# Moving a PSUM evacuation from the Vector to the Scalar engine in `messages`, and splitting the dense `gru` multiply between GpSimd and Vector

A Trainium2 kernel in raw Bass, reviewed for correctness before it was run.

## The reference

~~~python
import numpy as np
import jax
import jax.numpy as jnp
def _softmax(x, axis=-1):
    return jax.nn.softmax(x, axis=axis)
def _gelu(x):
    return jax.nn.gelu(x, approximate=True)
def _silu(x):
    return jax.nn.silu(x)
def _sigmoid(x):
    return jax.nn.sigmoid(x)
def _layernorm(x, axis=-1, eps=1e-05):
    m = jnp.mean(x, axis=axis, keepdims=True)
    v = jnp.var(x, axis=axis, keepdims=True)
    return (x - m) / jnp.sqrt(v + eps)
def _scatter_add(tgt, idx, src, axis=0):
    return tgt.at[idx].add(src)
def _segment_sum(src, seg, n):
    return jax.ops.segment_sum(src, seg, n)
kernel_name = 'mk_gnn_preln_d4_gnn_r64_c1bc0d'
def setup_inputs(seed: int=0):
    np.random.seed(seed)
    _w = jnp.asarray
    def _rec_inputs():
        import jax
        import jax.numpy as jnp
        _gk = jax.random.key(seed)
        x = -0.000202 + 1 * jax.random.normal(jax.random.fold_in(_gk, 1), (100000, 128), jnp.float32)
        src = jax.random.randint(jax.random.fold_in(_gk, 2), (25000,), 0, 100000, jnp.int32)
        dst = jnp.minimum((100000 * jax.random.uniform(jax.random.fold_in(_gk, 3), (25000,)) ** 2.0).astype(jnp.int32), 99999)
        _o = jnp.argsort(dst, stable=True)
        src = src[_o]
        dst = dst[_o]
        edge_attr_128 = -8.16379e-05 + 0.999858 * jax.random.normal(jax.random.fold_in(_gk, 12), (25000, 128), jnp.float32)
        edge_type_9 = jax.random.randint(jax.random.fold_in(_gk, 14), (25000,), 0, 9, jnp.int32)
        return (x, src, dst, edge_attr_128, edge_type_9)
    x, src, dst, edge_attr_128, edge_type_9 = _rec_inputs()
    def _L0_gnn_setup():
        import jax, jax.numpy as jnp
        import numpy as np
        N_NODES = 50000
        N_EDGES = 25000
        D_IN = 128
        D_HID = 128
        D_OUT = 128
        def _sage_mean(h, src, dst, inv_deg, W_neigh, W_self, b_self):
            neigh_sum = jax.ops.segment_sum(h[src], dst, num_segments=h.shape[0])
            h_neigh = neigh_sum * inv_deg
            return h @ W_self.T + b_self + h_neigh @ W_neigh.T
        key = jax.random.key(seed)
        ks = jax.random.split(key, 12)
        s = 0.05
        return {'x': jax.random.normal(ks[0], (N_NODES, D_IN), jnp.float32), 'src': jax.random.randint(ks[1], (N_EDGES,), 0, N_NODES), 'dst': jax.random.randint(ks[2], (N_EDGES,), 0, N_NODES), 'W_neigh1': jax.random.normal(ks[3], (D_HID, D_IN), jnp.float32) * s, 'W_self1': jax.random.normal(ks[4], (D_HID, D_IN), jnp.float32) * s, 'b_self1': jnp.zeros((D_HID,), jnp.float32), 'W_neigh2': jax.random.normal(ks[5], (D_HID, D_HID), jnp.float32) * s, 'W_self2': jax.random.normal(ks[6], (D_HID, D_HID), jnp.float32) * s, 'b_self2': jnp.zeros((D_HID,), jnp.float32), 'W_neigh3': jax.random.normal(ks[7], (D_OUT, D_HID), jnp.float32) * s, 'W_self3': jax.random.normal(ks[8], (D_OUT, D_HID), jnp.float32) * s, 'b_self3': jnp.zeros((D_OUT,), jnp.float32)}
    _L0_gnn_all = _L0_gnn_setup()
    _L0_gnn_in = {k: v for k, v in _L0_gnn_all.items() if k in ('W_neigh1', 'W_self1', 'b_self1', 'W_neigh2', 'W_self2', 'b_self2', 'W_neigh3', 'W_self3', 'b_self3')}
    del _L0_gnn_all
    def _L1_gnn_setup():
        import jax, jax.numpy as jnp
        import numpy as np
        N, E, DIN, DOUT = (100000, 12500, 128, 128)
        BN_EPS = 1e-05
        def _mean_agg(msg, seg_ids, n):
            summed = jax.ops.segment_sum(msg, seg_ids, num_segments=n)
            cnt = jax.ops.segment_sum(jnp.ones((msg.shape[0],), msg.dtype), seg_ids, num_segments=n)
            return summed / jnp.maximum(cnt, 1.0)[:, None]
        key = jax.random.key(seed)
        ks = jax.random.split(key, 10)
        node_embs = jax.random.normal(ks[0], (N, DIN), jnp.float32)
        edge_embs = jax.random.normal(ks[1], (E, DIN), jnp.float32)
        src = jax.random.randint(ks[2], (E,), 0, N, jnp.int32)
        dst = jax.random.randint(ks[3], (E,), 0, N, jnp.int32)
        s = 1.0 / np.sqrt(DIN)
        W_O = jax.random.uniform(ks[4], (DOUT, DIN), jnp.float32, -s, s)
        b_O = jax.random.uniform(ks[5], (DOUT,), jnp.float32, -s, s)
        W_I = jax.random.uniform(ks[6], (DOUT, DIN), jnp.float32, -s, s)
        b_I = jax.random.uniform(ks[7], (DOUT,), jnp.float32, -s, s)
        W_S = jax.random.uniform(ks[8], (DOUT, DIN), jnp.float32, -s, s)
        b_S = jax.random.uniform(ks[9], (DOUT,), jnp.float32, -s, s)
        gamma = jnp.ones((DOUT,), jnp.float32)
        beta = jnp.zeros((DOUT,), jnp.float32)
        return dict(node_embs=node_embs, edge_embs=edge_embs, src=src, dst=dst, W_O=W_O, b_O=b_O, W_I=W_I, b_I=b_I, W_S=W_S, b_S=b_S, gamma=gamma, beta=beta)
    _L1_gnn_all = _L1_gnn_setup()
    _L1_gnn_in = {k: v for k, v in _L1_gnn_all.items() if k in ('W_O', 'b_O', 'W_I', 'b_I', 'W_S', 'b_S', 'gamma', 'beta')}
    del _L1_gnn_all
    def _L2_gnn_setup():
        import jax, jax.numpy as jnp
        import numpy as np
        NUM_EDGE_TYPES = 8
        HIDDEN = 128
        N_NODES = 50000
        N_EDGES = 9375
        def _gru_cell(x, h, W_ih, W_hh, b_ih, b_hh):
            H = h.shape[-1]
            gi = x @ W_ih.T + b_ih
            gh = h @ W_hh.T + b_hh
            i_r, i_z, i_n = (gi[:, :H], gi[:, H:2 * H], gi[:, 2 * H:])
            h_r, h_z, h_n = (gh[:, :H], gh[:, H:2 * H], gh[:, 2 * H:])
            r = jax.nn.sigmoid(i_r + h_r)
            z = jax.nn.sigmoid(i_z + h_z)
            n = jnp.tanh(i_n + r * h_n)
            return (1.0 - z) * n + z * h
        key = jax.random.key(seed)
        ks = jax.random.split(key, 10)
        H = HIDDEN
        h = jax.random.normal(ks[0], (N_NODES, H), dtype=jnp.float32)
        edge_index = jax.random.randint(ks[1], (2, N_EDGES), 0, N_NODES, dtype=jnp.int32)
        edge_type = jax.random.randint(ks[2], (N_EDGES,), 0, NUM_EDGE_TYPES + 1, dtype=jnp.int32)
        s = 1.0 / np.sqrt(H)
        W_msg = jax.random.uniform(ks[3], (H, H), jnp.float32, -s, s)
        b_msg = jax.random.uniform(ks[4], (H,), jnp.float32, -s, s)
        edge_embed = jax.random.normal(ks[5], (NUM_EDGE_TYPES + 1, H), dtype=jnp.float32)
        W_ih = jax.random.uniform(ks[6], (3 * H, H), jnp.float32, -s, s)
        W_hh = jax.random.uniform(ks[7], (3 * H, H), jnp.float32, -s, s)
        b_ih = jax.random.uniform(ks[8], (3 * H,), jnp.float32, -s, s)
        b_hh = jax.random.uniform(ks[9], (3 * H,), jnp.float32, -s, s)
        return {'h': h, 'edge_index': edge_index, 'edge_type': edge_type, 'num_nodes': N_NODES, 'W_msg': W_msg, 'b_msg': b_msg, 'edge_embed': edge_embed, 'W_ih': W_ih, 'W_hh': W_hh, 'b_ih': b_ih, 'b_hh': b_hh}
    _L2_gnn_all = _L2_gnn_setup()
    _L2_gnn_in = {k: v for k, v in _L2_gnn_all.items() if k in ('W_msg', 'b_msg', 'edge_embed', 'W_ih', 'W_hh', 'b_ih', 'b_hh')}
    del _L2_gnn_all
    def _L3_gnn_setup():
        import jax, jax.numpy as jnp
        import numpy as np
        N = 100000
        E = 25000
        D = 128
        key = jax.random.key(seed)
        k1, k2, k3, k4 = jax.random.split(key, 4)
        features = jax.random.normal(k1, (N, D), dtype=jnp.float32)
        W = jax.random.normal(k2, (D, D), dtype=jnp.float32) / np.sqrt(D).astype(np.float32)
        b = jax.random.normal(k3, (D,), dtype=jnp.float32) * 0.01
        edge_index = jax.random.randint(k4, (2, E), 0, N, dtype=jnp.int64)
        return {'features': features, 'W': W, 'b': b, 'edge_index': edge_index}
    _L3_gnn_all = _L3_gnn_setup()
    _L3_gnn_in = {k: v for k, v in _L3_gnn_all.items() if k in ('W', 'b')}
    del _L3_gnn_all
    return {'x': x, 'src': src, 'dst': dst, 'edge_attr_128': edge_attr_128, 'edge_type_9': edge_type_9, 'L0_gnn_W_neigh1': _L0_gnn_in['W_neigh1'], 'L0_gnn_W_self1': _L0_gnn_in['W_self1'], 'L0_gnn_b_self1': _L0_gnn_in['b_self1'], 'L0_gnn_W_neigh2': _L0_gnn_in['W_neigh2'], 'L0_gnn_W_self2': _L0_gnn_in['W_self2'], 'L0_gnn_b_self2': _L0_gnn_in['b_self2'], 'L0_gnn_W_neigh3': _L0_gnn_in['W_neigh3'], 'L0_gnn_W_self3': _L0_gnn_in['W_self3'], 'L0_gnn_b_self3': _L0_gnn_in['b_self3'], 'L1_gnn_W_O': _L1_gnn_in['W_O'], 'L1_gnn_b_O': _L1_gnn_in['b_O'], 'L1_gnn_W_I': _L1_gnn_in['W_I'], 'L1_gnn_b_I': _L1_gnn_in['b_I'], 'L1_gnn_W_S': _L1_gnn_in['W_S'], 'L1_gnn_b_S': _L1_gnn_in['b_S'], 'L1_gnn_gamma': _L1_gnn_in['gamma'], 'L1_gnn_beta': _L1_gnn_in['beta'], 'L2_gnn_W_msg': _L2_gnn_in['W_msg'], 'L2_gnn_b_msg': _L2_gnn_in['b_msg'], 'L2_gnn_edge_embed': _L2_gnn_in['edge_embed'], 'L2_gnn_W_ih': _L2_gnn_in['W_ih'], 'L2_gnn_W_hh': _L2_gnn_in['W_hh'], 'L2_gnn_b_ih': _L2_gnn_in['b_ih'], 'L2_gnn_b_hh': _L2_gnn_in['b_hh'], 'L3_gnn_W': _L3_gnn_in['W'], 'L3_gnn_b': _L3_gnn_in['b']}
def reference(x, src, dst, edge_attr_128, edge_type_9, L0_gnn_W_neigh1, L0_gnn_W_self1, L0_gnn_b_self1, L0_gnn_W_neigh2, L0_gnn_W_self2, L0_gnn_b_self2, L0_gnn_W_neigh3, L0_gnn_W_self3, L0_gnn_b_self3, L1_gnn_W_O, L1_gnn_b_O, L1_gnn_W_I, L1_gnn_b_I, L1_gnn_W_S, L1_gnn_b_S, L1_gnn_gamma, L1_gnn_beta, L2_gnn_W_msg, L2_gnn_b_msg, L2_gnn_edge_embed, L2_gnn_W_ih, L2_gnn_W_hh, L2_gnn_b_ih, L2_gnn_b_hh, L3_gnn_W, L3_gnn_b):
    import jax
    import jax.numpy as jnp
    def _L0_gnn_ref(x, src, dst, W_neigh1, W_self1, b_self1, W_neigh2, W_self2, b_self2, W_neigh3, W_self3, b_self3):
        import jax, jax.numpy as jnp
        import numpy as np
        N_NODES = 50000
        N_EDGES = 25000
        D_IN = 128
        D_HID = 128
        D_OUT = 128
        def _sage_mean(h, src, dst, inv_deg, W_neigh, W_self, b_self):
            neigh_sum = jax.ops.segment_sum(h[src], dst, num_segments=h.shape[0])
            h_neigh = neigh_sum * inv_deg
            return h @ W_self.T + b_self + h_neigh @ W_neigh.T
        n = x.shape[0]
        deg = jax.ops.segment_sum(jnp.ones((src.shape[0],), x.dtype), dst, num_segments=n)
        inv_deg = (1.0 / jnp.maximum(deg, 1.0))[:, None]
        h = jax.nn.relu(_sage_mean(x, src, dst, inv_deg, W_neigh1, W_self1, b_self1))
        h = jax.nn.relu(_sage_mean(h, src, dst, inv_deg, W_neigh2, W_self2, b_self2))
        h = _sage_mean(h, src, dst, inv_deg, W_neigh3, W_self3, b_self3)
        return h
    def _L1_gnn_ref(node_embs, edge_embs, src, dst, W_O, b_O, W_I, b_I, W_S, b_S, gamma, beta):
        import jax, jax.numpy as jnp
        import numpy as np
        N, E, DIN, DOUT = (100000, 12500, 128, 128)
        BN_EPS = 1e-05
        def _mean_agg(msg, seg_ids, n):
            summed = jax.ops.segment_sum(msg, seg_ids, num_segments=n)
            cnt = jax.ops.segment_sum(jnp.ones((msg.shape[0],), msg.dtype), seg_ids, num_segments=n)
            return summed / jnp.maximum(cnt, 1.0)[:, None]
        n = node_embs.shape[0]
        ho = _mean_agg(node_embs[src] - edge_embs, dst, n)
        hi = _mean_agg(node_embs[dst] - edge_embs, src, n)
        h = (ho @ W_O.T + b_O + hi @ W_I.T + b_I + node_embs @ W_S.T + b_S) / 3.0
        mu = jnp.mean(h, axis=0)
        var = jnp.mean(jnp.square(h - mu), axis=0)
        return (h - mu) / jnp.sqrt(var + BN_EPS) * gamma + beta
    def _L2_gnn_ref(h, edge_index, edge_type, num_nodes, W_msg, b_msg, edge_embed, W_ih, W_hh, b_ih, b_hh):
        import jax, jax.numpy as jnp
        import numpy as np
        NUM_EDGE_TYPES = 8
        HIDDEN = 128
        N_NODES = 50000
        N_EDGES = 9375
        def _gru_cell(x, h, W_ih, W_hh, b_ih, b_hh):
            H = h.shape[-1]
            gi = x @ W_ih.T + b_ih
            gh = h @ W_hh.T + b_hh
            i_r, i_z, i_n = (gi[:, :H], gi[:, H:2 * H], gi[:, 2 * H:])
            h_r, h_z, h_n = (gh[:, :H], gh[:, H:2 * H], gh[:, 2 * H:])
            r = jax.nn.sigmoid(i_r + h_r)
            z = jax.nn.sigmoid(i_z + h_z)
            n = jnp.tanh(i_n + r * h_n)
            return (1.0 - z) * n + z * h
        src = edge_index[0]
        dst = edge_index[1]
        src_h = h[src] @ W_msg.T + b_msg
        emb = edge_embed[jnp.clip(edge_type, 0, NUM_EDGE_TYPES)]
        msg = src_h + emb
        messages = jax.ops.segment_sum(msg, dst, num_segments=num_nodes)
        h_new = _gru_cell(messages, h[:num_nodes], W_ih, W_hh, b_ih, b_hh)
        result = jnp.zeros_like(h).at[:num_nodes].set(h_new)
        return result
    def _L3_gnn_ref(features, W, b, edge_index):
        import jax, jax.numpy as jnp
        import numpy as np
        N = 100000
        E = 25000
        D = 128
        n = features.shape[0]
        h = features @ W.T + b
        src, dst = (edge_index[0], edge_index[1])
        msgs = jnp.take(h, dst, axis=0)
        agg = jax.ops.segment_sum(msgs, src, num_segments=n)
        deg = jax.ops.segment_sum(jnp.ones((src.shape[0],), h.dtype), src, num_segments=n)
        return jnp.where(deg[:, None] > 0, agg / deg[:, None], jnp.zeros_like(agg))
    edge_index = jnp.stack([src, dst])
    h = jnp.maximum(_layernorm(x, axis=-1), 0.0)
    x = x + _L0_gnn_ref(h, src, dst, L0_gnn_W_neigh1, L0_gnn_W_self1, L0_gnn_b_self1, L0_gnn_W_neigh2, L0_gnn_W_self2, L0_gnn_b_self2, L0_gnn_W_neigh3, L0_gnn_W_self3, L0_gnn_b_self3)
    h = jnp.maximum(_layernorm(x, axis=-1), 0.0)
    x = x + _L1_gnn_ref(h, edge_attr_128, src, dst, L1_gnn_W_O, L1_gnn_b_O, L1_gnn_W_I, L1_gnn_b_I, L1_gnn_W_S, L1_gnn_b_S, L1_gnn_gamma, L1_gnn_beta)
    h = jnp.maximum(_layernorm(x, axis=-1), 0.0)
    x = x + _L2_gnn_ref(h, edge_index, edge_type_9, 100000, L2_gnn_W_msg, L2_gnn_b_msg, L2_gnn_edge_embed, L2_gnn_W_ih, L2_gnn_W_hh, L2_gnn_b_ih, L2_gnn_b_hh)
    h = jnp.maximum(_layernorm(x, axis=-1), 0.0)
    x = x + _L3_gnn_ref(h, L3_gnn_W, L3_gnn_b, edge_index)
    return x
_drawn_inputs = setup_inputs
def setup_inputs(seed=0):
    import zlib
    import numpy as np
    out = dict(_drawn_inputs(seed))
    spreads = {'L0_gnn_b_self1': (0.0, 0.505),
     'L0_gnn_b_self2': (0.0, 0.1),
     'L0_gnn_b_self3': (0.0, 0.1),
     'L1_gnn_gamma': (1.0, 0.2),
     'L1_gnn_beta': (0.0, 0.1)}
    factors = {'L1_gnn_b_O': 64.0,
     'L1_gnn_b_I': 64.0,
     'L1_gnn_b_S': 64.0,
     'L2_gnn_b_msg': 8.0,
     'L2_gnn_b_ih': 3.559,
     'L2_gnn_b_hh': 6.217,
     'L3_gnn_b': 21.45}
    for name, (base, spread) in spreads.items():
        noise = np.random.default_rng([zlib.crc32(name.encode()), seed]).standard_normal(out[name].shape)
        drawn = base * np.exp(spread * noise) if base else spread * noise
        out[name] = jnp.asarray(drawn.astype(out[name].dtype))
    for name, factor in factors.items():
        out[name] = (out[name] * factor).astype(out[name].dtype)
    return out
~~~

## The kernel before

This version passed the check below.

Parts that the change does not touch are left out, as marked.

~~~python
from contextlib import ExitStack
import concourse.bass as bass
from concourse import mybir
F32 = mybir.dt.float32
BF16 = mybir.dt.bfloat16
I32 = mybir.dt.int32
ALU = mybir.AluOpType
ACT = mybir.ActivationFunctionType
AX = mybir.AxisListType
D = 128
TILE = 4
ROWS = TILE * 128
EP = 125
EG = TILE * EP
LN_EPS = 1e-5
TYPES = 9
CHUNKS = 4
class Steps:
    def __init__(self, eng, sem, base):
        self.eng, self.sem, self.value = eng, sem, base
    def did(self, instruction):
        instruction.then_inc(self.sem, 1)
        self.value = self.value + 1
    def wait(self):
        self.eng.wait_ge(self.sem, self.value)
def sweep(eng, first, n, last, body, unroll=4, back=3, ahead=3, special=1):
    together(eng, [(first, n, last, special, body)], unroll, back, ahead)
def together(eng, parts, unroll=4, back=3, ahead=3):
    start = unroll * -(-(back + 1) // unroll)
    end = start + unroll * max(0, min((n - special - ahead - start) // unroll for _, n, _, special, _ in parts))
    def step(i):
        for first, n, last, _, body in parts:
            if first <= i <= last:
                body(i, i % unroll, lambda g: 0 <= g < n)
    for i in range(min(p[0] for p in parts), start):
        step(i)
    if end > start:
        with eng.Fori(start // unroll, end // unroll) as k:
            for u in range(unroll):
                for _, _, _, _, body in parts:
                    body(k * unroll + u, u, lambda g: True)
    for i in range(end, max(p[2] for p in parts) + 1):
        step(i)
def slot_value(g, s, slots=4):
    return (g - s) * (16 // slots) + 16
class Net:
    def __init__(self, nc, ctx, N, E):
        self.nc, self.ctx, self.N, self.E = nc, ctx, N, E
    def sb(self, name, shape, dt=F32):
        return self.ctx.enter_context(self.nc.sbuf_tensor(name, shape, dt))
    def sem(self, name):
        return self.ctx.enter_context(self.nc.semaphore(name))
# ... lines 53 to 57 left out
def load_weights(nc, m, a):
# ... lines 59 to 85 left out
    raw = early.enter_context(nc.sbuf_tensor("weights_raw", [128, len(mats), D], F32))
    bmsg = early.enter_context(nc.sbuf_tensor("bmsg_rows", [TYPES, D], F32))
    rest = [early.enter_context(nc.sbuf_tensor(f"embed_rest{k}", [TYPES, D], F32)) for k in range(3)]
    piece = [early.enter_context(nc.sbuf_tensor(f"embed_part{k}", [TYPES, D], BF16)) for k in range(3)]
    ids = early.enter_context(nc.sbuf_tensor("ids", [TYPES, 1], F32))
# ... lines 91 to 142 left out
class Phase:
    def __init__(self, m, name):
        self.m, self.name, self.stack, self.used = m, name, ExitStack(), []
    def sb(self, name, shape, dt=F32):
        return self.stack.enter_context(self.m.nc.sbuf_tensor(f"{self.name}_{name}", shape, dt))
    def slots(self, name, shape, dt=F32, count=4):
        return [self.sb(f"{name}_{k}", shape, dt) for k in range(count)]
    def sem(self, name):
        self.used.append(self.m.nc.alloc_semaphore(f"{self.name}_{name}"))
# ... lines 152 to 180 left out
class DenseFirst:
    def __init__(self, nc, m, a, P, first_group, n):
        N = m.N
# ... lines 184 to 207 left out
        FIRST, LAST = -3, n + 2
# ... lines 209 to 231 left out
        def vector(dve):
            def body(i, u, has):
                p, q = u % 2, (u + 1) % 2
                if has(i + 1) or has(i - 2):
                    dve.wait_ge(s_sd, i + 2)
                    if has(i - 4):
                        dve.wait_ge(s_n2, i - 3)
                    nc.vector.reciprocal(rs[q][:], sd[q][:]).then_inc(s_dv, 1)
                    dve.wait_ge(s_dv, 2 * (i + 2) + 1)
                    nc.vector.scalar_tensor_tensor(nb[q][:], mv[q][:, :, 0], -1.0, rs[q][:], ALU.mult, ALU.mult).then_inc(s_dv, 1)
                    dve.wait_ge(s_dv, 2 * (i + 2) + 2)
                if has(i + 1):
# ... lines 244 to 272 left out
            def setup():
                nc.vector.memset(mv[0][:], 1.0).then_inc(s_dv, 1)
                nc.vector.memset(mv[1][:], 1.0).then_inc(s_dv, 1)
                dve.wait_ge(s_dv, 2)
            setup()
            return FIRST + 1, n, LAST, 1, body
        def scalar(act):
# ... lines 280 to 282 left out
            def body(i, u, has):
# ... lines 284 to 312 left out
                if has(i - 1) or has(i + 2):
                    act.wait_ge(s_mv, 2 * (i + 3))
                    nc.scalar.activation(sd[p][:], mv[p][:, :, 1], ACT.Sqrt, bias=m.col["eps"]).then_inc(s_sd, 1)
            return FIRST + 1, n, LAST, 1, body
        def gpsimd(pool):
# ... lines 318 to 403 left out
def order_edges(nc, m, a):
    E = m.E
    T = E // EP
    n = T // TILE
    SPAN = E // EP
    PIECE = E // 5
    COPIES = 10
    tables = {k: nc.dram_tensor("sorted_" + k, [E, 1], I32, kind="Internal").ap() for k in ("dst", "src", "edge_type_9")}
    m.edge = {k: t.rearrange("e o -> (e o)") for k, t in tables.items()}
    m.edge["ea"] = nc.dram_tensor("sorted_edge_attr", [E, D], F32, kind="Internal").ap()
    m.ea_copied = 16 * COPIES
    m.s_ea = m.nc.alloc_semaphore("edge_attr_copied")
# ... lines 416 to 522 left out
def edges_setup(nc, m, a):
    N, E = m.N, m.E
    T = E // EP
    TC = T // 2
    LOW = 256
    NH = -(-N // LOW)
    BIG = float(1 << 22)
# ... lines 530 to 548 left out
    m.VT = nc.dram_tensor("values", [T * 128, D], F32, kind="Internal").ap()
    m.XD = nc.dram_tensor("x_of_dst", [E, D], F32, kind="Internal").ap()
    m.H1 = nc.dram_tensor("h1_of_dst", [E, D], F32, kind="Internal").ap()
    m.LT = nc.dram_tensor("leaving_values", [E, D], F32, kind="Internal").ap()
    m.TB1 = nc.dram_tensor("layer1_rows", [2 * E, D], F32, kind="Internal").ap()
    m.TB2 = nc.dram_tensor("layer2_rows", [2 * E, D], F32, kind="Internal").ap()
    m.HDa = nc.dram_tensor("hidden_a", [T // TILE * 128, EG], F32, kind="Internal").ap()
    m.HDb = nc.dram_tensor("hidden_b", [T // TILE * 128, EG], F32, kind="Internal").ap()
    m.KD = nc.dram_tensor("keys_dst", [T, EP], F32, kind="Internal").ap()
    m.KS = nc.dram_tensor("keys_src", [T, EP], F32, kind="Internal").ap()
    m.KT = nc.dram_tensor("keys_type", [T, EP], F32, kind="Internal").ap()
    NODES = nc.dram_tensor("degree_and_position", [LOW * NH, 2], F32, kind="Internal").ap()
    keep = ExitStack()
    def sb(name, shape, dt=F32):
        return keep.enter_context(nc.sbuf_tensor("es_" + name, shape, dt))
# ... lines 564 to 595 left out
    V_MASKS = 30
    ccr = [sb(f"ccr{c}", [TC, EP]) for c in range(2)]
    c_pos = [sb(f"c_pos{k}", [EP, TILE]) for k in range(4)]
    with nc.Block() as block:
# ... lines 600 to 637 left out
        def _(dve):
# ... lines 639 to 666 left out
            for c in range(2):
                nc.vector.tensor_scalar(corr[c][:], ish[c][:], pq[c][:, 0:1], None, ALU.mult).then_inc(s_v, 1)
                nc.vector.tensor_scalar(corr2[c][:], ist[c][:], pq[c][:, 1:2], None, ALU.mult).then_inc(s_v, 1)
            dve.wait_ge(s_v, 36)
            for c in range(2):
# ... lines 672 to 683 left out
            nc.vector.tensor_copy(m.i_dst[:], cdst[:]).then_inc(s_v, 1)
            nc.vector.tensor_scalar(m.i_src2[:], csrc[:], 2.0, None, ALU.mult).then_inc(s_v, 1)
            nc.vector.tensor_scalar(t1[:], cnf[:], BIG, None, ALU.mult).then_inc(s_v, 1)
            dve.wait_ge(s_v, 49)
            nc.vector.tensor_tensor(m.i_dstf[:], cdst[:], t1[:], ALU.add).then_inc(s_v, 1)
            nc.vector.scalar_tensor_tensor(t2[:], cdst[:], 2.0, t1[:], ALU.mult, ALU.add).then_inc(s_v, 1)
            dve.wait_ge(s_v, 51)
            nc.vector.tensor_copy(m.i_dst2f[:], t2[:]).then_inc(s_v, 1)
# ... lines 692 to 697 left out
            dve.wait_ge(s_v, 57)
            nc.vector.scalar_tensor_tensor(i_row[:], lo_f[:], float(NH), hi_f[:], ALU.mult, ALU.add).then_inc(s_v, 1)
            nc.vector.tensor_scalar(dhi_i[:], m.i_dst[:], 8, None, ALU.logical_shift_right).then_inc(s_v, 1)
            nc.vector.tensor_scalar(dlo_i[:], m.i_dst[:], LOW - 1, None, ALU.bitwise_and).then_inc(s_v, 1)
# ... lines 702 to 704 left out
            dve.wait_ge(s_v, 62)
            nc.vector.scalar_tensor_tensor(t3[:], dlo_f[:], float(NH), dhi_f[:], ALU.mult, ALU.add).then_inc(s_v, 1)
            dve.wait_ge(s_v, 63)
            nc.vector.scalar_tensor_tensor(t2[:], t3[:], 2.0, t1[:], ALU.mult, ALU.add).then_inc(s_v, 1)
            dve.wait_ge(s_v, 64)
            nc.vector.tensor_scalar(i_position[:], t2[:], 1.0, None, ALU.add).then_inc(s_v, 1)
# ... lines 711 to 840 left out
def share_segments(nc, m, name):
    TC, T = m.TC, m.T
    with Phase(m, name) as P:
        HL = P.sb("first_last", [128, 2, T])
        X = [[P.sb(f"rows{k}{c}", [TC, D]) for c in range(2)] for k in range(2)]
        R = [[P.sb(f"shared{k}{c}", [TC, D]) for c in range(2)] for k in range(2)]
# ... lines 847 to 916 left out
def edges_start(nc, m, a):
    n, E = m.T // TILE, m.E
    with Phase(m, "A") as P:
# ... lines 920 to 935 left out
        with nc.Block() as block:
# ... lines 937 to 946 left out
            def _(sp):
# ... lines 948 to 954 left out
                def body(i, u, has):
# ... lines 956 to 961 left out
                    if has(i - 1):
                        v = (u - 1) % 4
                        f.after(s_h, i - 1)
                        sp.dma_start(value_tiles(m, i - 1)[0:EP], hs[v][:]).then_inc(s_vo[v], 16)
                    if has(i - 2):
                        v = (u - 2) % 4
# ... lines 968 to 985 left out
            def _(dve):
                def body(i, u, has):
# ... lines 988 to 994 left out
                    if has(i):
# ... lines 996 to 999 left out
                        for c in range(TILE):
# ... lines 1001 to 1004 left out
                            nc.vector.scalar_tensor_tensor(hits[:, c, 0:e], srow[u][:, 0:e], m.csrc[:, t], m.before[:, c, 0:e],
                                                           ALU.is_equal, ALU.mult, accum_out=seen[:, t]).then_inc(s_c, 1)
                    if has(i - 2):
                        v = (u - 2) % 4
# ... lines 1009 to 1022 left out
                nc.vector.tensor_tensor(total[:], within[:], m.ccorr[:], ALU.add).then_inc(s_fin, 1)
                nc.vector.tensor_scalar(t3[:], seen[:], 0.5, float(1 << 22), ALU.is_gt, ALU.mult).then_inc(s_fin, 1)
                dve.wait_ge(s_fin, 2)
                nc.vector.reciprocal(m.inv_d[0:EP, :], total[:]).then_inc(s_fin, 1)
                nc.vector.tensor_tensor(m.i_srcf[:], m.csrc[:], t3[:], ALU.add).then_inc(s_fin, 1)
                nc.vector.scalar_tensor_tensor(t2[:], m.csrc[:], 2.0, t3[:], ALU.mult, ALU.add).then_inc(s_fin, 1)
                dve.wait_ge(s_fin, 5)
                nc.vector.tensor_scalar(m.i_src2f1[:], t2[:], 1.0, None, ALU.add).then_inc(s_fin, 1)
            @block.scalar
            def _(act):
                def body(i, u, has):
# ... lines 1034 to 1044 left out
                    if has(i - 2):
                        v = (u - 2) % 4
                        f.after(s_T, i - 2)
                        f.after(s_m1, i - 6)
                        nc.scalar.activation(hsT[v][:], bS[:, 0:EG], ACT.Copy).then_inc(s_hsT, 1)
                    if has(i - 3):
                        v = (u - 3) % 4
# ... lines 1052 to 1060 left out
            def _(pe):
                def body(i, u, has):
# ... lines 1063 to 1071 left out
                    if has(i - 2):
# ... lines 1073 to 1075 left out
                        f.after(s_hdT, i - 3)
                        first_last_sums(nc, m, hs[v], i - 2).then_inc(s_hl, 1)
                        for c in range(TILE):
                            nc.tensor.transpose(bS[:, c * EP:(c + 1) * EP], hs[v][:, c, :], m.ident[0:EP, 0:EP])
# ... lines 1080 to 1118 left out
def layer(nc, m, k, H_in, H_out, table):
    n = m.T // TILE
    with Phase(m, f"B{k}") as P:
# ... lines 1122 to 1125 left out
        with nc.Block() as block:
            @block.sync
            def _(sp):
# ... lines 1129 to 1132 left out
                def body(i, u, has):
# ... lines 1134 to 1136 left out
                    if has(i - 3):
# ... lines 1138 to 1140 left out
                        f.after(s_r, i - 3)
                        sp.dma_start(edge_rows(table, i - 3), rows[v][:]).then_inc(s_ro[v], 16)
                sweep(sp, -3, n, n + 2, body, back=4, ahead=3, special=0)
                finish(sp, s_oo, n)
                finish(sp, s_ro, n)
            @block.vector
            def _(dve):
                def body(i, u, has):
# ... lines 1149 to 1151 left out
                    if has(i - 2):
                        v = (u - 2) % 4
                        f.after(s_T, i - 2)
                        f.landed(s_ro, i - 6, v)
                        nc.vector.tensor_copy(rows[v][:], m.bank[4 + v % 2][0:EP, :].rearrange("p (c f) -> p c f", c=TILE)).then_inc(s_r, 1)
                sweep(dve, -1, n, n + 1, body, back=6, ahead=1, special=0)
            @block.scalar
            def _(act):
                def body(i, u, has):
                    f = Flow(act, has)
                    if has(i):
                        f.after(s_agg, i)
                        f.after(s_m, i - 4)
                        nc.scalar.activation(agg[u][:], m.bank[u % 2][:, 0:EG], ACT.Copy).then_inc(s_ac, 1)
                    if has(i - 1):
                        v = (u - 1) % 4
# ... lines 1168 to 1194 left out
def take(nc, m, a, k, table, chunk):
    n = m.T // TILE
    with Phase(m, f"G{k}") as P:
# ... lines 1198 to 1206 left out
        def sync(sp):
            def body(i, u, has):
                if has(i - 1):
                    f = Flow(sp, has)
                    v = (u - 1) % 4
                    f.landed(s_g, i - 1, v, 64)
                    sp.dma_start(value_tiles(m, i - 1)[0:EP], V[v][:]).then_inc(s_vo[v], 16)
            return 1, n, n, 0, body
        def tensor(pe):
            def body(i, u, has):
                if has(i - 1):
                    f = Flow(pe, has)
                    f.landed(s_g, i - 1, u - 1, 64)
                    first_last_sums(nc, m, V[(u - 1) % 4], i - 1).then_inc(s_hl, 1)
            return 1, n, n, 0, body
        beside(nc, m, a, P, chunk, sync=sync, gpsimd=gpsimd, tensor=tensor, sync_end=lambda sp: finish(sp, s_vo, n))
    share_segments(nc, m, f"G{k}_shared")
def third_layer(nc, m, a):
    n = m.T // TILE
    with Phase(m, "B3") as P:
# ... lines 1227 to 1235 left out
        with nc.Block() as block:
# ... lines 1237 to 1298 left out
            def _(act):
                def body(i, u, has):
# ... lines 1301 to 1309 left out
                    if has(i - 4):
                        f.after(s_T, i - 4)
                        f.landed(s_To, i - 8, u)
                        nc.scalar.activation(h1T[u][:], m.bank[4 + u % 2][:, 0:EG], ACT.Copy).then_inc(s_hT, 1)
                sweep(act, 0, n, n + 3, body, back=8, ahead=0, special=0)
            @block.tensor
# ... lines 1316 to 1338 left out
def incoming(nc, m, a):
    n = m.T // TILE
    with Phase(m, "G3") as P:
# ... lines 1342 to 1345 left out
        with nc.Block() as block:
# ... lines 1347 to 1354 left out
            def _(sp):
# ... lines 1356 to 1358 left out
                def body(i, u, has):
# ... lines 1360 to 1362 left out
                    if has(i - 3):
                        v = (u - 3) % 4
                        f.after(s_v, i - 3)
                        sp.dma_start(value_tiles(m, i - 3)[0:EP], V[v][:]).then_inc(s_vo[v], 16)
                sp.wait_ge(m.s_ea, m.ea_copied)
                sweep(sp, -3, n, n + 2, body, back=4, ahead=3, special=0)
# ... lines 1369 to 1399 left out
            def _(pe):
                def body(i, u, has):
                    f = Flow(pe, has)
                    f.after(s_v, i)
                    first_last_sums(nc, m, V[u], i).then_inc(s_hl, 1)
                sweep(pe, 0, n, n - 1, body, back=4, ahead=0, special=0)
    share_segments(nc, m, "G3_shared")
# ... lines 1407 to 1471 left out
def add_to_src(nc, m, name, load, table, index, weight=None):
    n = m.T // TILE
    with Phase(m, name) as P:
# ... lines 1475 to 1483 left out
        with nc.Block() as block:
# ... lines 1485 to 1542 left out
            def _(act):
                def body(i, u, has):
                    f = Flow(act, has)
                    if weight and has(i):
                        f.after(s_m, i)
                        f.after(s_w, i - 4)
                        nc.scalar.activation(sumT[u][:], m.bank[u % 2][:, 0:EG], ACT.Copy, scale=1.0 / 3.0).then_inc(s_sT, 1)
                    if has(i - 1):
                        v = (u - 1) % 4
# ... lines 1552 to 1565 left out
def batch_norm(nc, m, a):
    N = m.N
    n = -(-N // ROWS)
    with Phase(m, "BN") as P:
# ... lines 1570 to 1576 left out
        with nc.Block() as block:
            @block.sync
            def _(sp):
                def body(i, u, has):
                    f = Flow(sp, has)
                    f.after(s_T, i - 4)
                    rows, q = rows_of(i)
                    sp.dma_start(g[u][0:q], rows).then_inc(s_in[u], 16)
                sweep(sp, 0, n, n - 1, body, back=4, ahead=0, special=1)
            @block.tensor
# ... lines 1587 to 1602 left out
            def _(dve):
                def body(i, u, has):
                    f = Flow(dve, has)
                    f.after(s_T, i)
                    nc.vector.bn_stats(st[:, bass.ds(i * 6, 6)], m.bank[u][:, 0:TILE * rows_of(i)[1]]).then_inc(s_s, 1)
                sweep(dve, 0, n, n - 1, body, back=4, ahead=0, special=1)
                dve.wait_ge(s_s, n)
                nc.vector.bn_aggr(mv[:], st[:]).then_inc(s_v, 1)
                nc.vector.tensor_tensor(c[:, 5:6], m.col["bO"], m.col["bI"], ALU.add).then_inc(s_v, 1)
                dve.wait_ge(s_v, 2)
# ... lines 1613 to 1615 left out
                dve.wait_ge(s_v, 4)
                nc.vector.tensor_tensor(c[:, 3:4], c[:, 1:2], m.col["gamma"], ALU.mult).then_inc(s_v, 1)
                nc.vector.scalar_tensor_tensor(c[:, 2:3], c[:, 6:7], 1.0 / 3.0, mv[:, 0:1], ALU.mult, ALU.add).then_inc(s_v, 1)
                dve.wait_ge(s_v, 6)
                nc.vector.scalar_tensor_tensor(c[:, 7:8], c[:, 6:7], 1.0 / 3.0, c[:, 2:3], ALU.mult, ALU.subtract).then_inc(s_v, 1)
                dve.wait_ge(s_v, 7)
                nc.vector.scalar_tensor_tensor(c[:, 4:5], c[:, 7:8], c[:, 3:4], m.col["beta"], ALU.mult, ALU.add).then_inc(s_v, 1)
                dve.wait_ge(s_r, 1)
                nc.vector.tensor_copy(m.Arow[:], m.bank[4][:, 0:D])
                nc.vector.tensor_copy(m.Brow[:], m.bank[4][:, D:2 * D]).then_inc(s_v, 1)
            @block.scalar
            def _(act):
                act.wait_ge(s_v, 1)
                nc.scalar.activation(c[:, 0:1], mv[:, 1:2], ACT.Sqrt, bias=m.col["eps"]).then_inc(s_a, 1)
def messages(nc, m, a):
    n = m.T // TILE
    with Phase(m, "G4") as P:
# ... lines 1633 to 1640 left out
        with nc.Block() as block:
# ... lines 1642 to 1649 left out
            def _(sp):
# ... lines 1651 to 1654 left out
                def body(i, u, has):
                    f = Flow(sp, has)
                    if has(i + 3):
                        load(f, i + 3, (u + 3) % 4)
                    if has(i - 4):
                        f.after(s_v, i - 4)
                        sp.dma_start(value_tiles(m, i - 4)[0:EP], V[u][:]).then_inc(s_vo[u], 16)
                sweep(sp, -3, n, n + 3, body, back=4, ahead=3, special=0)
                finish(sp, s_vo, n)
            @block.vector
            def _(dve):
                def body(i, u, has):
                    f = Flow(dve, has)
                    if has(i - 1):
                        ln.finish(f, i - 1, (u - 1) % 4)
                    if has(i):
                        f.landed(s_g, i, u, 64)
                        nc.vector.tensor_tensor(t[u][:], x[u][:, :, D:2 * D], rows(m.Arow), ALU.mult).then_inc(s_t, 1)
                        dve.wait_ge(s_t, 2 * i + 1)
                        nc.vector.tensor_tensor(t2[u][:], t[u][:], rows(m.Brow), ALU.add).then_inc(s_t, 1)
                        dve.wait_ge(s_t, 2 * i + 2)
                        nc.vector.tensor_tensor(x2[u][:], t2[u][:], x[u][:, :, 0:D], ALU.add).then_inc(s_x2, 1)
                        f.after(s_x2, i)
                        ln.stats(dve, f, i, u, [x2[u][:, c, :] for c in range(TILE)])
                        f.landed(s_ty, i, u)
                        f.after(s_m, i - 4)
                        nc.vector.tensor_scalar(one[u][:], trow[u][:], m.type_id[:], None, ALU.is_equal).then_inc(s_one, 1)
                    if has(i - 3):
                        v = (u - 3) % 4
                        f.after(s_m, i - 3)
                        f.landed(s_vo, i - 7, v)
                        f.after(s_hl, i - 7)
                        nc.vector.tensor_copy(V[v][:], m.bank[2 + v % 2][0:EP, :].rearrange("p (c f) -> p c f", c=TILE)).then_inc(s_v, 1)
                sweep(dve, 0, n, n + 2, body, back=7, ahead=0, special=0)
            @block.scalar
            def _(act):
                def body(i, u, has):
                    f = Flow(act, has)
                    if has(i):
                        ln.root(f, i, u)
                    if has(i - 1):
                        v = (u - 1) % 4
                        f.after(ln.s_nb, i - 1)
                        f.after(s_T, i - 5)
                        ln.relu(h[v], [x2[v][:, c, :] for c in range(TILE)], v).then_inc(s_h, 1)
                    if has(i - 2):
                        v = (u - 2) % 4
                        f.after(s_T, i - 2)
                        f.after(s_m, i - 6)
                        nc.scalar.activation(hT[v][:], m.bank[v % 2][:, 0:EG], ACT.Copy).then_inc(s_hT, 1)
                sweep(act, 0, n, n + 1, body, back=6, ahead=0, special=0)
            @block.tensor
            def _(pe):
                def body(i, u, has):
                    f = Flow(pe, has)
                    if has(i - 2):
                        v = (u - 2) % 4
                        f.after(s_h, i - 2)
                        f.after(s_hT, i - 4)
                        for c in range(TILE):
                            last = nc.tensor.transpose(m.bank[v % 2][:, c * EP:(c + 1) * EP], h[v][:, c, :], m.ident[0:EP, 0:EP])
                        last.then_inc(s_T, 1)
                    if has(i - 3):
                        v = (u - 3) % 4
                        f.after(s_hT, i - 3)
                        f.after(s_one, i - 3)
                        f.after(s_v, i - 5)
                        for c in range(TILE):
                            cs, o = slice(c * EP, (c + 1) * EP), m.bank[2 + v % 2][0:EP, c * D:(c + 1) * D]
                            nc.tensor.matmul(o, hT[v][:, cs], m.w["msg"], start=True, stop=False)
                            last = nc.tensor.matmul(o, one[v][:, cs], m.embed[:], start=False, stop=True)
                        last.then_inc(s_m, 1)
                    if has(i - 4):
                        f.after(s_v, i - 4)
                        first_last_sums(nc, m, V[u], i - 4).then_inc(s_hl, 1)
                sweep(pe, 0, n, n + 3, body, back=5, ahead=0, special=0)
    share_segments(nc, m, "G4_shared")
def gru(nc, m, a, sparse):
    N = m.N
    np_, W = (EP, EG) if sparse else (128, ROWS)
    n = m.T // TILE if sparse else -(-N // ROWS)
    span = W // TILE
    with Phase(m, "B5" if sparse else "P3") as P:
        x = P.slots("x", [np_, TILE, 2 * D])
        xb, t, h = (P.slots(k, [np_, TILE, D], count=2) for k in ("xb", "gA", "h"))
        x2 = P.slots("x2", [np_, TILE, D], count=8)
        out = P.slots("out", [np_, TILE, D])
        hT, r, z, rn, nT, dT, q, hn = (P.slots(k, [128, W], count=4 if k in ("hT", "z", "n") else 2)
                                       for k in ("hT", "r", "z", "rn", "n", "d", "q", "hnew"))
        st, mv, ve = P.slots("st", [np_, TILE, 6]), P.slots("mv", [np_, TILE, 2]), P.slots("ve", [np_, TILE])
        rs, nb = P.slots("rs", [np_, TILE]), P.slots("nb", [np_, TILE])
        s_x, s_o = P.sems("x_in"), P.sems("out")
        names = ("xb", "t", "x2", "st", "mv", "ve", "rs", "nb", "h", "T", "hT", "r_sum", "z_sum", "gates", "r", "z", "rn", "n", "d", "q", "hnew", "back", "fin")
        s = {k: P.sem(k) for k in names}
        bT, bB = m.bank[0:2]
        bR, bZ, bN = (m.bank[2:3], m.bank[3:4], m.bank[4:5]) if sparse else (m.bank[2:4], m.bank[4:6], m.bank[6:8])
        bI, bA = m.bank[5:7]
        B = len(bR)
        if sparse:
            V, krow, S = (P.slots("V", [EP + 2, TILE, D]), P.slots("krow", [EP + 2, EG]), P.slots("S", [EP + 2, EG]))
            agg, idx = P.slots("agg", [128, EG]), P.slots("idx", [EP, TILE], I32)
            hnm = P.slots("rnm", [128, W], count=2)
            s["t2"] = P.sem("t2")
            s_V, s_k = P.sems("V"), P.sems("k")
            s_sel, s_agg, s_ac, s_i = (P.sem(k) for k in ("sel", "agg", "aggcopy", "idx"))
        rows = lambda w: w[0:np_, :].unsqueeze(1).to_broadcast([np_, TILE, D])
        def base_of(g):
            return min(g * ROWS, N - ROWS) if isinstance(g, int) else g * ROWS
        special = 0 if sparse else 1
        per = 64 if sparse else 16
        with nc.Block() as block:
            @block.sync
            def _(sp):
                def load(f, i, u):
                    if sparse:
                        sum_loads(sp, m, f, i, u % 4, V, krow, s_V, s_k, s_sel, s_agg)
                    else:
                        f.after(s["x2"], i - 4)
                        sp.dma_start(x[u % 4][:], m.XG[bass.ds(base_of(i), ROWS), :].rearrange("(p j) f -> p j f", j=TILE))\
                          .then_inc(s_x[u % 4], 16)
# ... lines 1775 to 1782 left out
                            sp.dma_start(edge_rows(m.XD, i - 8), out[v][:]).then_inc(s_o[v], 16)
                        else:
                            lo = ((n - 1) * ROWS - (N - ROWS)) // TILE if isinstance(i, int) and i - 8 == n - 1 else 0
                            sp.dma_start(m.out[bass.ds(base_of(i - 8) + lo * TILE, ROWS - lo * TILE), :].rearrange("(p j) f -> p j f", j=TILE),
                                         out[v][lo:128]).then_inc(s_o[v], 16)
                sweep(sp, -3, n, n + 7, body, unroll=8, back=8, ahead=3, special=special)
                finish(sp, s_o, n)
            @block.gpsimd
            def _(pool):
                def body(i, u, has):
                    f = Flow(pool, has)
                    if has(i - 1):
                        v = (u - 1) % 4
                        f.after(s["h"], i - 5)
                        f.after(s["ve"], i - 1)
                        nc.gpsimd.tensor_tensor(rs[v][:], ve[v][:], m.minus_half[0:np_, :], ALU.pow).then_inc(s["rs"], 1)
                    if has(i - 5):
                        v = (u - 5) % 4
                        f.after(s["n"], i - 5)
                        f.after(s["q"], i - 7)
                        nc.gpsimd.tensor_tensor(dT[v % 2][:], hT[v][:], nT[v][:], ALU.subtract).then_inc(s["d"], 1)
                    if has(i + 1):
                        v = (u + 1) % 4
                        if not sparse:
                            f.after(s["x2"], i - 1)
                            f.landed(s_x, i + 1, v, per)
                            nc.gpsimd.tensor_tensor(xb[v % 2][:], x[v][:, :, 0:D], rows(m.Brow), ALU.add).then_inc(s["xb"], 1)
                            nc.gpsimd.tensor_tensor(t[v % 2][:], x[v][:, :, D:2 * D], rows(m.Arow), ALU.mult).then_inc(s["t"], 1)
                    if sparse and has(i + 2):
                        g = Flow(pool, has, m)
                        g.after(s["x2"], i - 2)
                        gather(nc, pool, g, m.i_dst, idx, s_i, i + 2, (u + 2) % 4, m.XG, x, s_x)
                sweep(pool, -2 if sparse else -1, n, n + 4, body, unroll=8, back=7, ahead=2, special=special)
            @block.vector
            def _(dve):
                def body(i, u, has):
                    f = Flow(dve, has)
                    if has(i - 8):
                        v = u % 4
                        f.after(s["back"], i - 8)
                        f.landed(s_o, i - 12, v)
                        nc.vector.tensor_tensor(out[v][:], bB[0:np_, :].rearrange("p (c f) -> p c f", c=TILE), x2[u][:], ALU.add)\
                          .then_inc(s["fin"], 1)
                    if sparse and has(i + 1):
                        selectors(nc, m, f, i + 1, (u + 1) % 4, krow, S, s_k, s_sel, s_agg, mean=False)
                    if has(i):
                        v = u % 4
                        if sparse:
                            f.landed(s_x, i, v, per)
                            nc.vector.tensor_tensor(t[v % 2][:], x[v][:, :, D:2 * D], rows(m.Arow), ALU.mult).then_inc(s["t"], 1)
                            nc.vector.tensor_tensor(xb[v % 2][:], x[v][:, :, 0:D], rows(m.Brow), ALU.add).then_inc(s["xb"], 1)
                        f.after(s["t"], i)
                        f.after(s["xb"], i)
                        f.after(s["fin"], i - 8)
                        nc.vector.tensor_tensor(x2[u][:], t[v % 2][:], xb[v % 2][:], ALU.add).then_inc(s["x2"], 1)
                    if has(i - 6):
                        v = (u - 6) % 4
                        f.after(s["d"], i - 6)
                        nc.vector.tensor_tensor(q[v % 2][:], z[v][:], dT[v % 2][:], ALU.mult).then_inc(s["q"], 1)
                    if has(i):
                        v = u % 4
                        f.after(s["x2"], i)
                        for j in range(TILE):
                            last = nc.vector.bn_stats(st[v][:, j, :], x2[u][:, j, :])
                        last.then_inc(s["st"], 1)
                    if has(i - 6):
                        v = (u - 6) % 4
                        f.after(s["q"], i - 6)
                        f.after(s["back"], i - 8)
                        nc.vector.tensor_tensor(hn[v % 2][:], nT[v][:], q[v % 2][:], ALU.add).then_inc(s["hnew"], 1)
                    if has(i):
                        v = u % 4
                        Flow(dve, has, m).after(s["st"], i)
                        for j in range(TILE):
                            last = nc.vector.bn_aggr(mv[v][:, j, :], st[v][:, j, :])
                        last.then_inc(s["mv"], 1)
                        f.after(s["mv"], i)
                        nc.vector.tensor_scalar(ve[v][:], mv[v][:, :, 1], LN_EPS, None, ALU.add).then_inc(s["ve"], 1)
                    if has(i - 1):
                        v = (u - 1) % 4
                        f.after(s["rs"], i - 1)
                        nc.vector.scalar_tensor_tensor(nb[v][:], mv[v][:, :, 0], -1.0, rs[v][:], ALU.mult, ALU.mult).then_inc(s["nb"], 1)
                    if has(i - 4):
                        v = u % 4
# ... lines 1867 to 1872 left out
                        if sparse:
                            f.after(s["t2"], i - 4)
                            nc.vector.tensor_tensor(hnm[v % 2][:], rn[v % 2][:], bI[:, 0:W], ALU.add).then_inc(s["rn"], 1)
                sweep(dve, -1, n, n + 7, body, unroll=8, back=12, ahead=1, special=special)
            @block.scalar
            def _(act):
                def body(i, u, has):
                    f = Flow(act, has)
                    if sparse and has(i - 1):
                        v = (u - 1) % 4
                        f.after(s_agg, i - 1)
                        f.after(s["gates"], i - 5)
                        nc.scalar.activation(agg[v][:], bA[:, 0:EG], ACT.Copy).then_inc(s_ac, 1)
                    if has(i - 3):
                        v = (u - 3) % 4
                        f.after(s["T"], i - 3)
                        f.after(s["d"], i - 7)
                        nc.scalar.activation(hT[v][:], bT[:, 0:W], ACT.Copy).then_inc(s["hT"], 1)
                    if has(i - 5):
                        v = (u - 5) % 4
                        f.after(s["rn"], i - 5)
                        f.after(s["hnew"], i - 9)
                        nc.scalar.activation(nT[v][:], (hnm if sparse else rn)[v % 2][:], ACT.Tanh, bias=m.col["bih_n"]).then_inc(s["n"], 1)
                    if has(i - 2):
                        v = (u - 2) % 4
# ... lines 1898 to 1912 left out
            def _(pe):
                def body(i, u, has):
# ... lines 1915 to 1925 left out
                    if has(i - 4):
# ... lines 1927 to 1932 left out
                        for bank, gate in ((bR, "r"), (bZ, "z"), (bN, "n")):
# ... lines 1934 to 1937 left out
                            if sparse and gate == "n":
                                last = nc.tensor.matmul(bI[:, 0:W], m.w["ih_n"], agg[v][:], start=True, stop=True)
                            last.then_inc(s[{"r": "r_sum", "z": "z_sum", "n": "gates"}[gate]], 1)
                    if has(i - 7):
                        v = (u - 7) % 4
# ... lines 1943 to 1948 left out
def leaving(nc, m, a):
    n = m.T // TILE
    with Phase(m, "O1") as P:
# ... lines 1952 to 1956 left out
        with nc.Block() as block:
# ... lines 1958 to 1997 left out
            def _(act):
                def body(i, u, has):
# ... lines 2000 to 2007 left out
                    if has(i - 2):
                        v = (u - 2) % 4
                        f.after(s_T, i - 2)
                        f.after(s_m, i - 6)
                        nc.scalar.activation(hT[v][:], m.bank[v % 2][:, 0:EG], ACT.Copy).then_inc(s_hT, 1)
                sweep(act, 0, n, n + 1, body, back=6, ahead=0, special=0)
            @block.tensor
# ... lines 2015 to 2033 left out
def network(nc, m, a):
    with ExitStack() as ctx:
        m.ctx = ctx
        m.bank = [ctx.enter_context(nc.psum_tensor(f"bank{k}", [128, 512], F32)) for k in range(8)]
        m.XG = nc.dram_tensor("node_table", [m.N, 2 * D], F32, kind="Internal").ap()
# ... lines 2039 to 2057 left out
def kernel(**inputs):
# ... lines 2059 to 2064 left out
    for name, value in inputs.items():
        arrays[name] = _np.ascontiguousarray(value)
        a[name] = nc.dram_tensor(name, list(arrays[name].shape), _mybir.dt.from_np(arrays[name].dtype), kind="ExternalInput").ap()
    N, E = arrays["x"].shape[0], arrays["src"].shape[0]
    m = Net(nc, None, N, E)
    m.out = nc.dram_tensor("out", [N, D], _mybir.dt.float32, kind="ExternalOutput").ap()
# ... lines 2071 to 2074 left out
~~~

## The change

The change rebalances engine load in two phases. In `messages` the copy of the message bank into `V` moves from the Vector queue to the Scalar queue, with its waits unchanged and the sweep bounds adjusted. In the dense form of `gru`, GpSimd multiplies only the first `SHARE = 3` of four row blocks by `Arow`, and the Vector engine multiplies the fourth. A new semaphore `t_rest` orders the Vector engine's part before the `x2` sum.

~~~diff
--- before.py
+++ after.py
@@ -12,8 +12,9 @@
 ROWS = TILE * 128
 EP = 125
 EG = TILE * EP
 LN_EPS = 1e-5
+SHARE = 3
 TYPES = 9
 CHUNKS = 4
 class Steps:
     def __init__(self, eng, sem, base):
@@ -1678,15 +1679,9 @@
                         ln.stats(dve, f, i, u, [x2[u][:, c, :] for c in range(TILE)])
                         f.landed(s_ty, i, u)
                         f.after(s_m, i - 4)
                         nc.vector.tensor_scalar(one[u][:], trow[u][:], m.type_id[:], None, ALU.is_equal).then_inc(s_one, 1)
-                    if has(i - 3):
-                        v = (u - 3) % 4
-                        f.after(s_m, i - 3)
-                        f.landed(s_vo, i - 7, v)
-                        f.after(s_hl, i - 7)
-                        nc.vector.tensor_copy(V[v][:], m.bank[2 + v % 2][0:EP, :].rearrange("p (c f) -> p c f", c=TILE)).then_inc(s_v, 1)
-                sweep(dve, 0, n, n + 2, body, back=7, ahead=0, special=0)
+                sweep(dve, 0, n, n, body, back=5, ahead=0, special=0)
             @block.scalar
             def _(act):
                 def body(i, u, has):
                     f = Flow(act, has)
@@ -1701,9 +1696,15 @@
                         v = (u - 2) % 4
                         f.after(s_T, i - 2)
                         f.after(s_m, i - 6)
                         nc.scalar.activation(hT[v][:], m.bank[v % 2][:, 0:EG], ACT.Copy).then_inc(s_hT, 1)
-                sweep(act, 0, n, n + 1, body, back=6, ahead=0, special=0)
+                    if has(i - 3):
+                        v = (u - 3) % 4
+                        f.after(s_m, i - 3)
+                        f.landed(s_vo, i - 7, v)
+                        f.after(s_hl, i - 7)
+                        nc.scalar.activation(V[v][:], m.bank[2 + v % 2][0:EP, :].rearrange("p (c f) -> p c f", c=TILE), ACT.Copy).then_inc(s_v, 1)
+                sweep(act, 0, n, n + 2, body, back=7, ahead=0, special=0)
             @block.tensor
             def _(pe):
                 def body(i, u, has):
                     f = Flow(pe, has)
@@ -1743,9 +1744,9 @@
                                        for k in ("hT", "r", "z", "rn", "n", "d", "q", "hnew"))
         st, mv, ve = P.slots("st", [np_, TILE, 6]), P.slots("mv", [np_, TILE, 2]), P.slots("ve", [np_, TILE])
         rs, nb = P.slots("rs", [np_, TILE]), P.slots("nb", [np_, TILE])
         s_x, s_o = P.sems("x_in"), P.sems("out")
-        names = ("xb", "t", "x2", "st", "mv", "ve", "rs", "nb", "h", "T", "hT", "r_sum", "z_sum", "gates", "r", "z", "rn", "n", "d", "q", "hnew", "back", "fin")
+        names = ("xb", "t", "t_rest", "x2", "st", "mv", "ve", "rs", "nb", "h", "T", "hT", "r_sum", "z_sum", "gates", "r", "z", "rn", "n", "d", "q", "hnew", "back", "fin")
         s = {k: P.sem(k) for k in names}
         bT, bB = m.bank[0:2]
         bR, bZ, bN = (m.bank[2:3], m.bank[3:4], m.bank[4:5]) if sparse else (m.bank[2:4], m.bank[4:6], m.bank[6:8])
         bI, bA = m.bank[5:7]
@@ -1806,9 +1807,10 @@
                         if not sparse:
                             f.after(s["x2"], i - 1)
                             f.landed(s_x, i + 1, v, per)
                             nc.gpsimd.tensor_tensor(xb[v % 2][:], x[v][:, :, 0:D], rows(m.Brow), ALU.add).then_inc(s["xb"], 1)
-                            nc.gpsimd.tensor_tensor(t[v % 2][:], x[v][:, :, D:2 * D], rows(m.Arow), ALU.mult).then_inc(s["t"], 1)
+                            nc.gpsimd.tensor_tensor(t[v % 2][:, 0:SHARE, :], x[v][:, 0:SHARE, D:2 * D],
+                                                    rows(m.Arow)[:, 0:SHARE, :], ALU.mult).then_inc(s["t"], 1)
                     if sparse and has(i + 2):
                         g = Flow(pool, has, m)
                         g.after(s["x2"], i - 2)
                         gather(nc, pool, g, m.i_dst, idx, s_i, i + 2, (u + 2) % 4, m.XG, x, s_x)
@@ -1830,8 +1832,12 @@
                         if sparse:
                             f.landed(s_x, i, v, per)
                             nc.vector.tensor_tensor(t[v % 2][:], x[v][:, :, D:2 * D], rows(m.Arow), ALU.mult).then_inc(s["t"], 1)
                             nc.vector.tensor_tensor(xb[v % 2][:], x[v][:, :, 0:D], rows(m.Brow), ALU.add).then_inc(s["xb"], 1)
+                        else:
+                            nc.vector.tensor_tensor(t[v % 2][:, SHARE:, :], x[v][:, SHARE:, D:2 * D],
+                                                    rows(m.Arow)[:, SHARE:, :], ALU.mult).then_inc(s["t_rest"], 1)
+                            f.after(s["t_rest"], i)
                         f.after(s["t"], i)
                         f.after(s["xb"], i)
                         f.after(s["fin"], i - 8)
                         nc.vector.tensor_tensor(x2[u][:], t[v % 2][:], xb[v % 2][:], ALU.add).then_inc(s["x2"], 1)
~~~

## The check

The check is the build for the chip, then a run in the instruction-level simulator with its race detector on. The run must end, and the outputs must be finite and agree with the reference within bounds. The ways it can end:

A. it passes
B. a data race: two accesses to the same memory (SBUF, PSUM or DRAM) that nothing orders, a PSUM bank conflict among them
C. a semaphore race: a wait that different increments can meet, or an increment or clear that is not ordered with a wait and can change what the wait sees
D. deadlock or hang: instructions wait on each other for ever, whether the build finds the cycle, the simulator stops, or the run times out
E. NaN or inf turns up in an output or on the way
F. wrong values: finite, but they differ from the reference by more than the check allows
G. a read of memory that was never written or still holds another tile's data, or an access out of bounds
H. the build refuses the kernel: no space, an operand or instruction that the hardware rules do not allow, or a check of the builder such as low-precision accumulation
I. the chip stops the program with an error

## The review, before the run

**`gru`, dense: who orders the Vector read of `x` (least trust).**
- `x[v]` is written by the sync queue's load, which increments `s_x[u % 4]` by 16. Before the change the only dense reader was GpSimd, behind `f.landed(s_x, i + 1, v, per)`.
- The Vector engine now also reads it, in `nc.vector.tensor_tensor(t[v % 2][:, SHARE:, :], x[v][:, SHARE:, D:2 * D], ...)`. The `else:` branch has no `f.landed(s_x, i, v, per)`; that wait stands only under `if sparse:`.
- `f.after(s["t"], i)` and `f.after(s["xb"], i)` would imply the landing through GpSimd, but both come after the new multiply.

Could an earlier Vector wait cover it?
- GpSimd trip `i-1` runs `rs` of group `i-2`, then `d` of `i-6`, then waits for `x` of group `i` and issues `xb` and `t`.
- The latest GpSimd results the Vector engine has waited for by then, at trip `i-1`, are `rs` of `i-2`, `d` of `i-7` and `t`/`xb` of `i-1`. All precede the landing wait for group `i`.
- The wait on `rs` of `i-1` comes later in Vector trip `i`. `back` of `i-8` and `s_o` of `i-12` concern old groups.
- The Scalar and PE code shown works on groups `i-1` and older and never waits on `s_x`.

Group 0 is the plain case. The sweep starts at -1, where the dense body does nothing. At `i = 0` the first Vector instruction is this multiply, with no wait in the phase before it. The load of `x[0]` was issued only at sync trip -3. The Trainium skill ("DMA: Bandwidth & Descriptors") gives a fixed cost of about 2 µs per DMA and says only the full count of 16 means the data landed. The read therefore overlaps the DMA write. In steady state the data will usually be there, but nothing orders the two.

**`gru`, the rest.**
- `t[v % 2]`: GpSimd writes blocks 0–2 and Vector writes block 3, so the writes are disjoint. The previous reader, `x2` of `i-2`, is covered by GpSimd's `f.after(s["x2"], i - 1)` at its trip for `i+1`, and by the Vector engine's own `x2` waits.
- Reloading `x` waits for `x2` of `i-4`, which follows both multiplies through `t` and `t_rest`. Safe.
- `t_rest` gains one per group and the wait is for group `i`; the count is right. In the sparse form it is allocated and unused.
- The slices `0:3` and `3:4` of the broadcast `Arow` match their operands.

**`messages`.**
- `s_v` still has one writer and one increment per group. The store, the `i-5` bank guard on PE and `first_last_sums` wait on the same values.
- `V[v]` keeps its waits on `s_vo` and `s_hl` of `i-7`. The bank read follows `s_m` of `i-3`.
- The Vector engine lost its wait on `s_m` of `i-3`, so `x2[u]` reuse needs another guard against the Scalar `relu` of `i-4`. Scalar trip `i-2` waits for `s_T` of `i-4`, which PE raises after `s_h` of `i-4`. The root of `i-1` follows that wait, and `ln.finish(f, i - 1, ...)` depends on that root before `x2` is rewritten. Closed. The same chain covers `nb`.
- Trips: n = 200/4 = 50. Scalar runs to `n + 2`, so group 49 is copied at 52. Vector runs to `n`, so the last `ln.finish` is for 49. With `back=5` and `back=7` the loop still starts at 8.
- Deadlock: `hT` of `i-3` is issued one Scalar trip before the copy that waits for `s_m` of `i-3`. No cycle.
- An activation Copy from PSUM in fp32 with a 3-D pattern is legal, and its numerics match.

The unordered read of `x` should be reported as a race. A stale or never-written read seen first is the main alternative.

Chances: A 4%, B 87%, C 1%, D 1%, E 2%, F 2%, G 2%, H 1%, I 0%.

Forecast: B.

## The result

The version read memory that it had not written, or went out of bounds.

~~~text
RuntimeError: Attempt to read data for sbuf tensor P3_x_0 (id: 712) accessed memory that's potentially conflicting with
  - BN_g_1 (line 148, 
~~~

## The repair

A later version passed the same check. Against the failing version:

~~~diff
--- before.py
+++ after.py
@@ -1828,18 +1828,19 @@
                     if sparse and has(i + 1):
                         selectors(nc, m, f, i + 1, (u + 1) % 4, krow, S, s_k, s_sel, s_agg, mean=False)
                     if has(i):
                         v = u % 4
                         if sparse:
                             f.landed(s_x, i, v, per)
                             nc.vector.tensor_tensor(t[v % 2][:], x[v][:, :, D:2 * D], rows(m.Arow), ALU.mult).then_inc(s["t"], 1)
                             nc.vector.tensor_tensor(xb[v % 2][:], x[v][:, :, 0:D], rows(m.Brow), ALU.add).then_inc(s["xb"], 1)
                         else:
+                            f.landed(s_x, i, v, per)
                             nc.vector.tensor_tensor(t[v % 2][:, SHARE:, :], x[v][:, SHARE:, D:2 * D],
                                                     rows(m.Arow)[:, SHARE:, :], ALU.mult).then_inc(s["t_rest"], 1)
                             f.after(s["t_rest"], i)
                         f.after(s["t"], i)
                         f.after(s["xb"], i)
                         f.after(s["fin"], i - 8)
                         nc.vector.tensor_tensor(x2[u][:], t[v % 2][:], xb[v % 2][:], ALU.add).then_inc(s["x2"], 1)
                     if has(i - 6):
                         v = (u - 6) % 4
~~~

## Why

**The fault.** In the dense form of `gru` (the phase named `P3`), the change gives the Vector engine its first direct read of the slots `x`:

`nc.vector.tensor_tensor(t[v % 2][:, SHARE:, :], x[v][:, SHARE:, D:2 * D], ...)`

Each slot is filled by `sp.dma_start(x[u % 4][:], ...)`, which adds 16 to `s_x[u % 4]`. The only dense reader before was GpSimd, behind `f.landed(s_x, i + 1, v, per)`. On the Vector queue the same wait stands only under `if sparse:`. The new `else:` branch starts with the multiply itself.

The waits that would have implied the landing, `f.after(s["t"], i)` and `f.after(s["xb"], i)`, follow the multiply. They guard the `x2` sum, not the read of `x`. `f.after(s["t_rest"], i)` only orders the Vector engine's own product before that sum.

**The order of events for group 0.**
- The Vector sweep begins at -1. There `has(i)` is false, and the `selectors` part runs only when `sparse`, so nothing is issued.
- At `i = 0`, `has(i - 8)` is false, so the first Vector instruction of the phase is the new multiply on `x[0]`. No wait of this phase precedes it.
- The sync sweep begins at -3 with `ahead=3`, so the load of group 0 is issued at about the same time as the phase begins. It needs time to land, and nothing makes the Vector engine wait for it.

When the multiply ran, bytes of `x[0]` had evidently not yet been written by this phase. `Phase.sb` takes its tensors from a per-phase `ExitStack`, so a later phase can receive bytes that an earlier one used. The message shows this: a read of `P3_x_0` touched memory that is "potentially conflicting with" `BN_g_1`, a slot `g` of the `BN` phase. This read of bytes that still belonged to an earlier tensor was refused, and the run ended there.

**The repair.** It is one added line, `f.landed(s_x, i, v, per)`, before the multiply in the `else:` branch. The code of `landed` is left out; if it counts by `slot_value`, then with `per = 16` group 0 in slot 0 waits for 16, and group 4, the next in that slot, waits for 32. Each is the full count of that slot's loads up to then. The read now comes after the write in every group, so this cures the fault and does not merely silence the check.

Nothing else differs. `SHARE`, the split multiply, `t_rest`, and the move of the bank copy to the Scalar queue in `messages` are all in the version that passed. None of them had to be altered.

**What is not settled.** The message is cut off and does not name the reading instruction or its trip. That it was the Vector multiply follows from the one-line repair. That it was group 0 follows from slot 0 still holding the earlier phase's bytes. Whether the race detector would also have objected, on this group or a later one, was not run: the refused read came first.

## On a chip

It would do harm on a chip whenever the Vector engine reaches the multiply before the load has landed, as is likely for group 0: the fourth row block would be computed from bytes left by an earlier phase, and nothing in the code would notice. This rests on the code, which has no wait there, and on the Trainium skill page "DMA: Bandwidth & Descriptors", which gives about 2 µs of fixed cost per DMA and says only the full semaphore count means the data has landed; it was not run on a chip.

## The review in hindsight

The review named the cause exactly: the missing `f.landed(s_x, i, v, per)` in the `else:` branch, with group 0 as the plain case. It chose another letter, B, and gave G only 2%.

The step that went wrong is "should be reported as a race". That nothing orders the read and the DMA write is right; that the race detector would be the first check to stop the run was assumed. Its own trace said more: the multiply is the first Vector instruction of the phase, with no wait before it, so at that read the slot may well not have been written at all.

`self.stack.enter_context(self.m.nc.sbuf_tensor(...))` in `Phase` shows that tensors live only as long as their phase, so a fresh slot can sit on an earlier phase's bytes. Here, reading such bytes was refused at the read itself. The review called this "the main alternative", which does not fit a chance of 2%.

The trace of the GpSimd and Vector trips, and the closing of the `messages` questions, agree with the repair, which left those parts alone.

## What to carry to other kernels

When part of an operation moves to a second engine, list every input that the new instruction reads and find the wait on that engine's own queue, placed before it. A wait that the old engine performs covers the new instruction only if the new engine has already waited, directly or through a chain of waits, on an increment that the old engine made after that wait, or if a barrier of both engines lies between that wait and the new instruction. To forecast how a missing DMA wait shows itself, look at the first trip: if the slot was never filled in this phase, the simulator can refuse the read as one of another tensor's bytes before any race is reported.
